# A change to a kernel

A Trainium2 kernel in raw Bass for eight cores. Each change is traced through the code before it is run; then its result is given, and at the end why.

## The inputs

From the reference program:

~~~python
kernel_name = 'mk_prb_d1_jaxref_1024_d5003a'
def setup_inputs(seed: int = 0):
    np.random.seed(seed)
    _w = jnp.asarray
    def _L0_attn_setup():
        import jax, jax.numpy as jnp
        import numpy as np
        N_HEAD = 16
        GAMMA_MIN = 0.9
        GAMMA_MAX = 0.999
        GN_EPS = 1e-05
        def _gammas(n_head):
            lo = float(np.log(1.0 - GAMMA_MAX))
            hi = float(np.log(1.0 - GAMMA_MIN))
            return 1.0 - jnp.exp(jnp.linspace(lo, hi, n_head, dtype=jnp.float32))
        key = jax.random.key(seed)
        ks = jax.random.split(key, 5)
        B, T, C = (2, 2048, 1024)
        scale = 0.02
        return {'x': jax.random.normal(ks[0], (B, T, C), dtype=jnp.float32), 'wq': jax.random.normal(ks[1], (C, C), dtype=jnp.float32) * scale, 'wk': jax.random.normal(ks[2], (C, C), dtype=jnp.float32) * scale, 'wv': jax.random.normal(ks[3], (C, C), dtype=jnp.float32) * scale, 'wo': jax.random.normal(ks[4], (C, C), dtype=jnp.float32) * scale, 'gn_w': jnp.ones((C,), dtype=jnp.float32), 'gn_b': jnp.zeros((C,), dtype=jnp.float32)}
    _L0_attn_in = _L0_attn_setup()
    def _L0_ffn_setup():
        import jax, jax.numpy as jnp
        import numpy as np
        DIM = 1024
        HIDDEN = 3072
        SCALE = 1.0 / 127.0
        def _dequant(w_int, dtype):
            return w_int.astype(dtype) * jnp.asarray(SCALE, dtype)
        key = jax.random.key(seed)
        k_x, k_g, k_u, k_d = jax.random.split(key, 4)
        x = jax.random.normal(k_x, (4, 2048, DIM), dtype=jnp.float32)
        w_gate = jax.random.randint(k_g, (HIDDEN, DIM), -127, 128, dtype=jnp.int32)
        w_up = jax.random.randint(k_u, (HIDDEN, DIM), -127, 128, dtype=jnp.int32)
        w_down = jax.random.randint(k_d, (DIM, HIDDEN), -127, 128, dtype=jnp.int32)
        return {'x': x, 'w_gate': w_gate, 'w_up': w_up, 'w_down': w_down}
    _L0_ffn_in = _L0_ffn_setup()
    _d = {
        "L0_attn_x": _L0_attn_in["x"],
        "L0_attn_wq": _L0_attn_in["wq"],
        "L0_attn_wk": _L0_attn_in["wk"],
        "L0_attn_wv": _L0_attn_in["wv"],
        "L0_attn_wo": _L0_attn_in["wo"],
        "L0_attn_gn_w": _L0_attn_in["gn_w"],
        "L0_attn_gn_b": _L0_attn_in["gn_b"],
        "L0_ffn_w_gate": _L0_ffn_in["w_gate"],
        "L0_ffn_w_up": _L0_ffn_in["w_up"],
        "L0_ffn_w_down": _L0_ffn_in["w_down"],
    }
    _x0 = _d["L0_attn_x"]
    _d["L0_attn_x"] = jax.random.normal(jax.random.fold_in(jax.random.key(seed), 1), (32, 2048, 1024), dtype=_x0.dtype)
    del _x0
    return _d
~~~

## The kernel

This version passes the check below. Parts that the changes do not touch are left out, as marked.

~~~python
import numpy as np
import ml_dtypes
from contextlib import ExitStack
import concourse.bass as bass
import concourse.mybir as mybir
from concourse.bass_utils import run_bass_kernel_spmd
F32 = mybir.dt.float32
BF16 = mybir.dt.bfloat16
I32 = mybir.dt.int32
AF = mybir.ActivationFunctionType
ALU = mybir.AluOpType
B, T, C, H, D, FF = 32, 2048, 1024, 16, 64, 3072
NCORES = 8
BSEQ = B // NCORES
NC4 = 4
NU = 16
NP = 32
NF = BSEQ * NC4
NW = 12
R = 5
NJ = 16
L_FM = 12
NCL = 3
PAIRS = (0, 2, 4, 6, 8, 12, 14, 10)
K_ORDER = tuple(j + i for j in PAIRS for i in range(2))
SUM_ORDER = (0, 1, 2, 3, 4, 5, 6, 12, 7, 13, 8, 14, 9, 15, 10, 11)
COMBINED = ((0, 2, 4), (1, 3, 5), (6, 7))
N_AT = {q: n for n, q in enumerate((0, 2, 4, 1, 3, 5, 6, 7))}
LN_EPS = 1e-5
GN_EPS = 1e-5
INV127 = 1.0 / 127.0
CONSTS = (("ident", [128, 128], BF16), ("dq", [128, 1024], F32), ("dk", [128, 1024], F32),
          ("mask", [128, 128], F32), ("gm", [128, 1024], F32), ("g128", [128, 8], F32),
          ("bd64", [128, 128], F32), ("av32", [128, 128], F32), ("mhalf", [128, 16], F32),
          ("gnw", [128, 8], F32), ("gnb", [128, 8], F32))
def _gammas():
    lo = float(np.log(1.0 - 0.999))
    hi = float(np.log(1.0 - 0.9))
    lin = np.linspace(lo, hi, H, dtype=np.float32)
    return (1.0 - np.exp(lin.astype(np.float64)))
def make_consts():
    g = _gammas()
    i = np.arange(128, dtype=np.float64)
    dq = np.zeros((128, 8, 128), dtype=np.float32)
    dk = np.zeros((128, 8, 128), dtype=np.float32)
    gm = np.zeros((128, 8, 128), dtype=np.float32)
    g128 = np.zeros((128, 8), dtype=np.float32)
    bd = np.zeros((128, 128), dtype=np.float32)
    for half in range(2):
        rows = slice(64 * half, 64 * half + 64)
        bd[rows, rows] = 1.0 / 64.0
        for pr in range(8):
            h = 2 * pr + half
            dq[rows, pr] = (g[h] ** i).astype(np.float32)
            dk[rows, pr] = (g[h] ** (-i)).astype(np.float32)
            gm[rows, pr, rows] = np.float32(g[h] ** 128)
            g128[rows, pr] = np.float32(g[h] ** 128)
    mask = np.triu(np.ones((128, 128), dtype=np.float32))
    return dict(dq=dq.reshape(128, 1024), dk=dk.reshape(128, 1024), gm=gm.reshape(128, 1024),
                g128=g128, bd64=bd, mask=mask,
                av32=np.tile(np.eye(32, dtype=np.float32) / 8.0, (4, 4)),
                mhalf=np.full((128, 16), -0.5, dtype=np.float32),
                ident=np.eye(128, dtype=np.float32).astype(ml_dtypes.bfloat16))
# ... lines 64 to 84 left out
def d_pe0(f):
    return 15 * min(f, NCL) + 21 * max(0, f - NCL)
def d_ev0(f):
    return 8 * min(f, NCL) + 14 * max(0, f - NCL)
def build_nc():
    nc = bass.Bass("TRN2", target_bir_lowering=False)
    dram = {}
    dram["x"] = nc.dram_tensor("x", [BSEQ * NC4, 4, 128, C], F32, kind="ExternalInput").ap()
    dram["xq"] = nc.dram_tensor("xq", [BSEQ * NC4, 4, 128, C], F32, kind="ExternalInput").ap()
    dram["wa"] = nc.dram_tensor("wa", [12, 128, 2048], F32, kind="ExternalInput").ap()
    dram["wgu"] = nc.dram_tensor("wgu", [NW, 128, 4096], I32, kind="ExternalInput").ap()
    dram["wd"] = nc.dram_tensor("wd", [6, 128, 4096], I32, kind="ExternalInput").ap()
    dram["wo"] = nc.dram_tensor("wo", [2, 128, 4096], F32, kind="ExternalInput").ap()
    for nm, shp, dt in CONSTS:
        dram[nm] = nc.dram_tensor(nm, shp, dt, kind="ExternalInput").ap()
    dram["out"] = nc.dram_tensor("out", [BSEQ * NC4, 4, 128, C], F32, kind="ExternalOutput").ap()
    for nm, n in (("s_a", 6), ("s_gu", NW), ("s_d", 8), ("s_n", 14)):
        dram[nm] = nc.dram_tensor(nm, [n, 128, 4096], BF16, kind="Internal").ap()
    with ExitStack() as ctx:
        def S(name, shape, dt):
            return ctx.enter_context(nc.sbuf_tensor("sb_" + name, shape, dt))
        xn = S("xn", [128, 4 * 4096], BF16)
        yt = S("yt", [128, 4 * 4096], BF16)
        ha = S("ha", [128, 24 * 512], BF16)
        ring = [S(f"ring{i}", [128, 4096], BF16) for i in range(R)]
        sums = S("sums", [128, 3 * 4096], BF16)
        xt = [S(f"xt{i}", [128, 1024], F32) for i in range(4)]
        xtm = [S(f"xtm{i}", [128, 1024], BF16) for i in range(2)]
        cst = {nm: S(nm, shp, dt) for nm, shp, dt in CONSTS}
        ul = S("ul", [128, 1024], F32)
        ut = [S(f"ut{i}", [128, 384], F32) for i in range(2)]
        rt = [S(f"rt{i}", [128, 384], BF16) for i in range(2)]
        rl = [S(f"rl{i}", [128, 1024], BF16) for i in range(2)]
        silu = [S(f"silu{i}", [128, 512], F32) for i in range(2)]
        st6 = S("st6", [128, 96], F32)
        lnw = S("lnw", [128, 32], F32)
        lnr = S("lnr", [128, 32], F32)
        lnq = S("lnq", [128, 16], F32)
        lnp = S("lnp", [128, 48], F32)
        gst = S("gst", [128, 192], F32)
        gmv = S("gmv", [128, 16], F32)
        gr = S("gr", [128, 16], F32)
        gs = S("gs", [128, 32], F32)
        ab = S("ab", [128, 24], F32)
        vt2 = S("vt2", [128, 1024], BF16)
        ident = cst["ident"]
        qh = [ha[:, 4096 + 512 * i:4096 + 512 * (i + 1)] for i in range(4)]
        kh = [ha[:, 6144 + 512 * i:6144 + 512 * (i + 1)] for i in range(2)]
        vt = [ha[:, 7168:8192], ha[:, 8192:9216], vt2[:]]
        ktm = [ha[:, 9216 + 512 * i:9216 + 512 * (i + 1)] for i in range(2)]
        at = [ha[:, 10240 + 1024 * i:10240 + 1024 * (i + 1)] for i in range(2)]
        pb = [ctx.enter_context(nc.psum_tensor(f"pb{i}", [128, 512], F32)) for i in range(8)]
        def sem(name):
            return ctx.enter_context(nc.semaphore(name))
        c_in = {nm: sem("c_" + nm) for nm, _, _ in CONSTS}
        c_rest = {nm: sem("c_rest_" + nm) for nm in ("dq", "dk", "gm")}
# ... lines 141 to 150 left out
        v_pe, q_pe, k_pe, t_pe, s_pe, kv_pe, y_pe, l_pe = (
            sem(n) for n in ("v_pe", "q_pe", "k_pe", "t_pe", "s_pe", "kv_pe", "y_pe", "l_pe"))
        g_pe, u_pe, d_pe, gm_pe = (sem(n) for n in ("g_pe", "u_pe", "d_pe", "gm_pe"))
        v_ev, t_ev, y_ev, g_ev, cast_a, na_ev = (
            sem(n) for n in ("v_ev", "t_ev", "y_ev", "g_ev", "cast_a", "na_ev"))
        q_ev, k_ev, s_ev, st_ev, bn_ev, h_ev, d_ev, ln_v, gn_v, z_ev, x_ev, s52_ev, s1_ev = (
            sem(n) for n in ("q_ev", "k_ev", "s_ev", "st_ev", "bn_ev", "h_ev", "d_ev", "ln_v", "gn_v", "z_ev",
                             "x_ev", "s52_ev", "s1_ev"))
        nv_ev = sem("nv_ev")
        r_ev, aff, ln_p, gn_p, yap, cast_p = (sem(n) for n in ("r_ev", "aff", "ln_p", "gn_p", "yap", "cast_p"))
# ... lines 161 to 173 left out
        def piece(j):
            b = piece_at[j]
            t = yt[:, 4096 * b:4096 * (b + 1)] if b < 4 else xn[:, 4096 * (b - 2):4096 * (b - 1)]
            return t.bitcast(F32)
        def piece_to(j):
            hf, part, kind = j // 6, j // 3 % 2, j % 3
            t = ring[kind][:] if hf == 0 else sums[:, 4096 * kind:4096 * (kind + 1)]
            return t.rearrange("p (k n) -> p k n", k=8)[:, :, 256 * part:256 * part + 256]
        def proj_w(kind, s, hf):
            i = ("v", "q", "k").index(kind)
            return ring[slot_of[(kind, s, 0)]][:] if hf == 0 else sums[:, 4096 * i:4096 * (i + 1)]
        def proj_in(kind, s, hf):
            return landed[(kind, s, 0)] if hf == 0 else (s_in[("v", "q", "k").index(kind)], 16 * s)
        def d_block(f, q, a, c):
            slot = ring[slot_of[("d", f, q)]]
            return slot[:].rearrange("p (j a c n) -> p j a c n", j=2, a=2, c=2)[:, :, a, c, :]
# ... lines 190 to 197 left out
        def wait_n_out(e, n):
            if n > 1:
                e.wait_ge(n_st[n % 2], 16 * (1 + n % 2) * (n // 2))
            else:
                e.wait_ge(a_st, 96)
                e.wait_ge(v_pe, 2 * NU)
                e.wait_ge(k_pe, NP)
                if n == 1:
                    e.wait_ge(r_ev, 2 * NP)
        def a_tile(f, m):
            if m < 24:
                return ha[:, 512 * m:512 * (m + 1)]
            o = 4096 * (f % NC4) + 512 * (m - 24)
            return yt[:, o:o + 512]
        def xn_at(c, kc):
            return xn[:, 4096 * c + 512 * kc:4096 * c + 512 * (kc + 1)]
        def quad(t, g):
            return t[:].rearrange("p (k g f) -> p k g f", k=8, g=4)[:, :, g, :]
        def a_ln_chunk(s, c):
            if s == 0:
                return c + 1 if c < 3 else None
            return 4 * s + 3 if c == 1 else None
        def f_ln_chunk(f):
            s, i = divmod(f, NC4)
            return 4 * (s + 1) + i - 1 if i > 0 and s + 1 < BSEQ else None
        def sync_program(e):
            def load_x(key, mt):
                kind, n = key
                i = xjob[key]
                if i > 0:
                    before, m = jobs[i - 1]
                    if before == "ln":
                        e.wait_ge(aff, 4 * m + mt + 1)
                    else:
                        e.wait_ge(out_st[mt], 16 * (m + 1))
                e.dma_start(out=xt[mt][:], in_=dram["xq" if kind == "ln" else "x"][n, mt]).then_inc(x_in[mt], 16)
            def const(nm):
                e.dma_start(out=cst[nm][:], in_=dram[nm]).then_inc(c_in[nm], 16)
            def const_first(nm):
                e.dma_start(out=cst[nm][:, 0:256], in_=dram[nm][:, 0:256]).then_inc(c_in[nm], 16)
            def const_rest(nm):
                e.dma_start(out=cst[nm][:, 256:1024], in_=dram[nm][:, 256:1024]).then_inc(c_rest[nm], 16)
            def raw(j):
                if j >= 6:
                    before = max(i for i in range(j) if piece_at[i] == piece_at[j])
                    e.wait_ge(*cast_of[before])
                e.dma_start(out=piece(j), in_=dram["wa"][j]).then_inc(raw_in[j], 16)
            def wait_released(key):
                kind, a, b = key
# ... lines 247 to 285 left out
            def sums_load(s, kind):
                e.wait_ge(d_pe, d_pe0(4 * s - 1) + (3, 12, 15)[kind])
                e.dma_start(out=sums[:, 4096 * kind:4096 * (kind + 1)],
                            in_=dram["s_a"][3 + kind]).then_inc(s_in[kind], 16)
# ... lines 290 to 302 left out
            raw(2)
            const_first("dk")
            const("mask")
            const("g128")
            const_first("gm")
            raw(3)
            load_x(("ln", 1), 0)
# ... lines 310 to 355 left out
        def gpsimd_program(e):
            def cast(j):
                e.wait_ge(raw_in[j], 16)
                e.tensor_copy(piece_to(j), piece(j).rearrange("p (k n) -> p k n", k=8)).then_inc(cast_p, 1)
            def stage(i):
                if i < NW:
                    dst, src, done = dram["s_gu"][i], dram["wgu"][i], staged_gu[i]
                else:
                    q = i - NW
                    src = dram["wo"][q - 5] if q in (5, 6) else dram["wd"][min(q, 5)]
                    dst, done = dram["s_d"][q], staged_d[q]
                e.dma_start(out=dst.rearrange("p (a n) -> a p n", a=4),
                            in_=src.rearrange("p (a n) -> a p n", a=4)).then_inc(done, 16)
            def ln_scale(n):
                e.wait_ge(ln_v, 23 * n + 23)
                e.tensor_tensor(lnp[:, 32:48], lnp[:, 16:32], cst["mhalf"][:], ALU.pow).then_inc(ln_p, 1)
                e.wait_ge(ln_p, n + 1)
            def ln_apply(n, mt):
                e.wait_ge(x_in[mt], 16 * (xjob[("ln", n)] + 1))
                if 4 * n + mt >= 2:
                    e.wait_ge(x_ev, 4 * n + mt - 1)
                for g in range(4):
                    i = 4 * mt + g
                    m = e.tensor_scalar(quad(xtm[mt % 2], g), quad(xt[mt], g), lnp[:, i:i + 1],
                                        lnp[:, 32 + i:33 + i], ALU.add, ALU.mult)
                m.then_inc(aff, 1)
            def state(s, p):
                c, pr = divmod(p, 8)
                pg = NP * s + p
                gmp = cst["gm"][:, 128 * pr:128 * (pr + 1)]
                if pg == 0:
                    e.wait_ge(c_in["gm"], 16)
                elif pg == 2:
                    e.wait_ge(c_rest["gm"], 16)
                e.wait_ge(st_ev, 4 * pg + 3)
                if pg >= 2:
                    e.wait_ge(y_pe, pg - 1)
                e.tensor_tensor(rt[p % 2][:].rearrange("p (s n) -> p s n", s=3),
                                ut[p % 2][:].rearrange("p (s n) -> p s n", s=3),
                                gmp.unsqueeze(1).to_broadcast([128, 3, 128]), ALU.mult).then_inc(r_ev, 1)
                e.wait_ge(st_ev, 4 * pg + 4)
                e.tensor_tensor(rl[c % 2][:, 128 * pr:128 * (pr + 1)], ul[:, 128 * pr:128 * (pr + 1)],
                                gmp, ALU.mult).then_inc(r_ev, 1)
            e.wait_ge(c_in["mhalf"], 16)
            ln_scale(0)
            for mt in range(4):
                ln_apply(0, mt)
            staged = 0
            for s in range(BSEQ):
# ... lines 405 to 425 left out
                        ln_apply(n, 3)
                state(s, NP - 2)
                state(s, NP - 1)
                while s == 0 and staged < NW + 8:
                    stage(staged)
                    staged += 1
                e.wait_ge(gn_v, 17 * s + 14)
                e.tensor_tensor(gs[:, 24:32], gs[:, 16:24], cst["mhalf"][:, 0:8], ALU.pow).then_inc(gn_p, 1)
                e.wait_ge(gn_v, 17 * s + 17)
                for c in range(NC4):
# ... lines 436 to 455 left out
        def scalar_program(e):
            def cast(j):
                e.wait_ge(raw_in[j], 16)
                e.activation(piece_to(j), piece(j).rearrange("p (k n) -> p k n", k=8),
                             AF.Copy).then_inc(cast_a, 1)
            def evac_v(s, u, i):
                ug = NU * s + u
                e.wait_ge(v_pe, 2 * ug + i + 1)
                e.activation(vt[ug % 3][:, 512 * i:512 * (i + 1)], pb[i][:], AF.Copy).then_inc(v_ev, 1)
            def evac_t(s, p):
                e.wait_ge(t_pe, NP * s + p + 1)
                e.activation(ktm[p % 2], pb[3][:], AF.Copy).then_inc(t_ev, 1)
            def evac_y(s, p):
                e.wait_ge(y_pe, NP * s + p + 1)
                e.activation(yt[:, 512 * p:512 * (p + 1)], pb[7][:], AF.Copy).then_inc(y_ev, 1)
            def negate(f, q):
                n = N_AT[q]
# ... lines 473 to 525 left out
        def vector_program(e):
# ... lines 527 to 531 left out
            def ln_sums(n):
# ... lines 533 to 541 left out
                e.wait_ge(ln_v, v0 + 19)
                e.tensor_add(lnr[:, 16:32].unsqueeze(2), w[:, :, 0:1], w[:, :, 1:2]).then_inc(ln_v, 1)
            def ln_params(n):
                v0 = 23 * n
                e.wait_ge(l_pe, n + 1)
                e.wait_ge(aff, 4 * n)
                e.tensor_scalar(lnp[:, 0:16], pb[3][:, 0:16], -1.0, 0.0, ALU.mult, ALU.add).then_inc(ln_v, 1)
                e.wait_ge(ln_v, v0 + 21)
                e.tensor_mul(lnq[:], lnp[:, 0:16], lnp[:, 0:16]).then_inc(ln_v, 1)
                e.wait_ge(ln_v, v0 + 22)
                e.scalar_tensor_tensor(lnp[:, 16:32], pb[3][:, 16:32], LN_EPS, lnq[:],
                                       ALU.add, ALU.subtract).then_inc(ln_v, 1)
            def turn(n, mt):
                c = n % NC4
                e.wait_ge(aff, 4 * n + mt + 1)
                if n in (2, 3) and mt == 0:
                    e.wait_ge(*cast_of[n + 2])
                    e.wait_ge(*cast_of[n + 7])
                e.transpose(xn[:, 4096 * c:4096 * (c + 1)].rearrange("p (k t) -> p k t", k=8)[
                    :, :, 128 * mt:128 * (mt + 1)], xtm[mt % 2][:].rearrange("p (k t) -> p k t", k=8)
                    ).then_inc(x_ev, 1)
            def evac_q(s, p):
                pr = p % 8
                if s == 0 and p in (0, 2):
                    e.wait_ge((c_in if p == 0 else c_rest)["dq"], 16)
                e.wait_ge(q_pe, NP * s + p + 1)
                e.tensor_mul(qh[p % 4].rearrange("p (s t) -> p s t", s=4),
                             pb[2 if p % 2 == 0 else 1][:].rearrange("p (s t) -> p s t", s=4),
                             cst["dq"][:, 128 * pr:128 * (pr + 1)].unsqueeze(1).to_broadcast([128, 4, 128])
                             ).then_inc(q_ev, 1)
            def evac_k(s, p):
                pr = p % 8
                if s == 0 and p in (0, 2):
                    e.wait_ge((c_in if p == 0 else c_rest)["dk"], 16)
                e.wait_ge(k_pe, NP * s + p + 1)
                e.tensor_mul(kh[p % 2].rearrange("p (s t) -> p s t", s=4),
                             pb[0 if p % 2 == 0 else 2][:].rearrange("p (s t) -> p s t", s=4),
                             cst["dk"][:, 128 * pr:128 * (pr + 1)].unsqueeze(1).to_broadcast([128, 4, 128])
                             ).then_inc(k_ev, 1)
            def evac_s(s, p):
                if s == 0 and p == 0:
                    e.wait_ge(c_in["mask"], 16)
                e.wait_ge(s_pe, NP * s + p + 1)
                for hh in range(2):
                    e.tensor_mul(at[p % 2][:, 512 * hh:512 * (hh + 1)].rearrange("p (s t) -> p s t", s=4),
                                 pb[5 + hh][:].rearrange("p (s t) -> p s t", s=4),
                                 cst["mask"][:].unsqueeze(1).to_broadcast([128, 4, 128])).then_inc(s_ev, 1)
            def state(s, p):
                pg = NP * s + p
                pr = p % 8
                if s == 0 and p == 0:
                    e.wait_ge(c_in["g128"], 16)
                if p < 8:
                    e.wait_ge(z_ev, 2 * s + 1)
                e.wait_ge(kv_pe, pg + 1)
                if pg >= 2:
                    e.wait_ge(r_ev, 2 * pg - 3)
                last = ul[:, 128 * pr:128 * (pr + 1)]
                for k in range(4):
                    if k > 0:
                        e.wait_ge(st_ev, 4 * pg + k)
                    src = last if k == 0 else ut[p % 2][:, 128 * (k - 1):128 * k]
                    dst = last if k == 3 else ut[p % 2][:, 128 * k:128 * (k + 1)]
                    e.scalar_tensor_tensor(dst, src, cst["g128"][:, pr:pr + 1], pb[4][:, 128 * k:128 * (k + 1)],
                                           ALU.mult, ALU.add).then_inc(st_ev, 1)
            def y_stats(s, p):
                c, pr = divmod(p, 8)
                o = 24 * pr + 6 * c
                e.wait_ge(y_ev, NP * s + p + 1)
                e.bn_stats(gst[:, o:o + 6], yt[:, 512 * p:512 * (p + 1)]).then_inc(bn_ev, 1)
# ... lines 612 to 679 left out
            for s in range(BSEQ):
                if s > 0:
                    e.wait_ge(r_ev, 2 * NP * s)
                    e.wait_ge(n_st[1], 32 * 4)
                e.memset(ul[:], 0.0).then_inc(z_ev, 1)
                e.memset(rl[1][:], 0.0).then_inc(z_ev, 1)
                for u in range(NU):
                    c, g = divmod(u, 4)
                    n = a_ln_chunk(s, c)
# ... lines 689 to 703 left out
                    evac_k(s, 2 * u)
                    if n is not None and g == (2 if n == 1 else 1):
                        ln_params(n)
                    evac_q(s, 2 * u + 1)
                    if u > 0:
                        state(s, 2 * u - 1)
                    evac_s(s, 2 * u)
                    if n == 1:
                        if g == 1:
                            ln_stats(n, 1)
# ... lines 714 to 737 left out
                for f in range(NC4 * s, NC4 * s + NC4):
                    n = f_ln_chunk(f)
                    i = f % NC4
                    for fm in range(24):
                        if i == 0 and fm == 1:
                            state(s, NP - 2)
                            evac_s(s, NP - 1)
                        if i == 0 and fm == 3:
                            state(s, NP - 1)
# ... lines 747 to 824 left out
        def tensor_program(e):
            def ln_mean(n):
                e.wait_ge(ln_v, 23 * n + 20)
                e.matmul(pb[3][:, 0:32], cst["av32"][:], lnr[:], start=True, stop=True).then_inc(l_pe, 1)
# ... lines 829 to 838 left out
            def proj_qk(kind, s, p, bank, done):
                c, pr = divmod(p, 8)
                w = proj_w(kind, s, pr // 4)
                for kc in range(8):
                    o = 512 * kc + 128 * (pr % 4)
                    m = e.matmul(pb[bank][:], w[:, o:o + 128], xn_at(c, kc), start=kc == 0, stop=kc == 7)
                m.then_inc(done, 1)
            def ret_t(s, p):
                e.wait_ge(k_ev, NP * s + p + 1)
                e.wait_ge(t_ev, NP * s + p)
                k = kh[p % 2]
                for b in range(4):
                    m = e.matmul(pb[3][:, 128 * b:128 * (b + 1)], k[:, 128 * b:128 * (b + 1)], ident[:],
                                 start=True, stop=True)
                m.then_inc(t_pe, 1)
            def ret_kv(s, p):
                pg = NP * s + p
                e.wait_ge(t_ev, pg + 1)
                e.wait_ge(st_ev, 4 * pg)
                v = vt[(pg // 2) % 3]
                for b in range(4):
                    m = e.matmul(pb[4][:, 128 * b:128 * (b + 1)], ktm[p % 2][:, 128 * b:128 * (b + 1)],
                                 v[:, 256 * b + 128 * (p % 2):256 * b + 128 * (p % 2) + 128],
                                 start=True, stop=True)
                m.then_inc(kv_pe, 1)
            def ret_cross(s, p):
                pg = NP * s + p
                c, pr = divmod(p, 8)
                e.wait_ge(y_ev, pg)
                e.wait_ge(z_ev, 2 * s + 2)
                e.wait_ge(r_ev, 2 * pg + 1)
                q = qh[p % 4]
                for b in range(4):
                    st = rl[(c + 1) % 2][:, 128 * pr:128 * (pr + 1)] if b == 0 else \
                        rt[p % 2][:, 128 * (b - 1):128 * b]
                    e.matmul(pb[7][:, 128 * b:128 * (b + 1)], st, q[:, 128 * b:128 * (b + 1)],
                             start=b == 0, stop=False, skip_group_check=True)
            def ret_inner(s, p):
                pg = NP * s + p
                e.wait_ge(s_ev, 2 * pg + 2)
                v = vt[(pg // 2) % 3]
                for b in range(4):
                    for hh in range(2):
                        o = 256 * b + 128 * (p % 2) + 64 * hh
                        m = e.matmul(pb[7][64 * hh:64 * hh + 64, 128 * b:128 * (b + 1)], v[:, o:o + 64],
                                     at[p % 2][:, 512 * hh + 128 * b:512 * hh + 128 * (b + 1)],
                                     start=False, stop=b == 3, skip_group_check=True)
                m.then_inc(y_pe, 1)
            def ret_s(s, p):
                pg = NP * s + p
                e.wait_ge(k_ev, pg + 1)
                e.wait_ge(q_ev, pg + 1)
                e.wait_ge(s_ev, 2 * pg)
                k = kh[p % 2]
                q = qh[p % 4]
                for b in range(4):
                    for hh in range(2):
                        part = slice(64 * hh, 64 * hh + 64)
                        m = e.matmul(pb[5 + hh][:, 128 * b:128 * (b + 1)], k[part, 128 * b:128 * (b + 1)],
                                     q[part, 128 * b:128 * (b + 1)], start=True, stop=True)
                m.then_inc(s_pe, 1)
            def retention(s, p):
                if 1 <= p <= NP:
                    ret_kv(s, p - 1)
                if p >= 2:
                    ret_cross(s, p - 2)
                if p < NP:
                    e.wait_ge(ln_v, 23 * l_done)
                    ret_t(s, p)
                if p >= 2:
                    ret_inner(s, p - 2)
                if p < NP:
                    ret_s(s, p)
            e.wait_ge(c_in["av32"], 16)
            ln_mean(0)
            l_done = 1
            e.wait_ge(c_in["ident"], 16)
            for s in range(BSEQ):
                for u in range(NU):
# ... lines 918 to 940 left out
                    proj_qk("q", s, 2 * u, 2, q_pe)
                    if n is not None and g == (2 if n == 1 else 1):
                        e.wait_ge(t_ev, 2 * ug)
                        ln_mean(n)
                        l_done += 1
                    e.wait_ge(v_ev, 2 * ug + 1)
                    if s == 0 and c == 0:
                        e.wait_ge(*cast_of[3 * g + 2])
                    elif c == 0 and g % 2 == 0:
                        e.wait_ge(*proj_in("k", s, g // 2))
                    proj_qk("k", s, 2 * u, 0, k_pe)
                    e.wait_ge(v_ev, 2 * ug + 2)
                    proj_qk("q", s, 2 * u + 1, 1, q_pe)
                    if u == 0 and s > 0:
                        e.wait_ge(d_ev, d_ev0(4 * s))
                    retention(s, 2 * u)
                    e.wait_ge(q_ev, 2 * ug + 1)
                    proj_qk("k", s, 2 * u + 1, 2, k_pe)
                for f in range(NC4 * s, NC4 * s + NC4):
                    i = f % NC4
                    for fm in range(24):
                        w, m2 = divmod(fm, 2)
                        for t, done in ((0, g_pe), (1, u_pe)):
# ... lines 964 to 988 left out
                            if i == 0:
                                if tile == 1:
                                    retention(s, NP - 1)
                                elif tile == 4:
                                    retention(s, NP)
                                elif tile == 7:
                                    retention(s, NP + 1)
                                elif tile == 14:
                                    e.wait_ge(t_ev, NP * (s + 1))
                                    e.wait_ge(c_in["bd64"], 16)
                                    e.wait_ge(gn_v, 17 * s + 11)
                                    e.matmul(pb[3][:, 0:16], cst["bd64"][:], gr[:], start=True,
                                             stop=True).then_inc(gm_pe, 1)
                    def plain(q):
                        e.wait_ge(*landed[("d", f, q)])
# ... lines 1004 to 1048 left out
                                         stop=step > 4 and 8 * half + pos == 15, skip_group_check=True)
                        return m
                    if i == 0:
                        e.wait_ge(st_ev, 4 * NP * (s + 1))
                        e.wait_ge(s_ev, 2 * NP * (s + 1))
                        e.wait_ge(y_ev, NP * (s + 1))
                    else:
                        e.wait_ge(d_ev, d_ev0(f))
                    if f < NCL:
                        e.wait_ge(ln_v, 23 * l_done)
                        if i == 0:
                            e.wait_ge(gn_v, 17 * s + 12)
# ... lines 1061 to 1086 left out
def _slabs(wT, cols):
    k, n = wT.shape
    a = wT.reshape(k // 128, 128, n // cols, cols).transpose(2, 1, 0, 3)
    return np.ascontiguousarray(a.reshape(n // cols, 128, (k // 128) * cols))
def _quads(wT):
    k, n = wT.shape
    a = wT.reshape(k // 512, 4, 128, n).transpose(0, 2, 1, 3)
    return np.ascontiguousarray(a.reshape(k // 512, 128, 4 * n))
# ... lines 1095 to 1111 left out
    for core in range(NCORES):
# ... lines 1113 to 1119 left out
~~~

## The check

Each version is built for the chip and then run in the instruction-level simulator with its race detector on. The run must end, and the outputs must be finite and agree with the reference within bounds. A version can fail by a data race, a semaphore race, a deadlock, NaN or inf, wrong values, a read of memory that it has not written, or a refusal by the build. The simulator fills memory that was never written with NaN and refuses most reads of bytes that still belong to an earlier tile.

## Change 1, to the kernel above

~~~diff
--- before.py
+++ after.py
@@ -29,8 +29,8 @@
 LN_EPS = 1e-5
 GN_EPS = 1e-5
 INV127 = 1.0 / 127.0
-CONSTS = (("ident", [128, 128], BF16), ("dq", [128, 1024], F32), ("dk", [128, 1024], F32),
-          ("mask", [128, 128], F32), ("gm", [128, 1024], F32), ("g128", [128, 8], F32),
+CONSTS = (("ident", [128, 128], BF16), ("dq", [128, 2048], F32), ("dk", [128, 2048], F32),
+          ("mask", [128, 256], F32), ("gm", [128, 1024], F32), ("g256", [128, 8], F32),
           ("bd64", [128, 128], F32), ("av32", [128, 128], F32), ("mhalf", [128, 16], F32),
           ("gnw", [128, 8], F32), ("gnb", [128, 8], F32))
 def _gammas():
@@ -40,11 +40,11 @@
     return (1.0 - np.exp(lin.astype(np.float64)))
 def make_consts():
     g = _gammas()
-    i = np.arange(128, dtype=np.float64)
-    dq = np.zeros((128, 8, 128), dtype=np.float32)
-    dk = np.zeros((128, 8, 128), dtype=np.float32)
+    i = np.arange(256, dtype=np.float64)
+    dq = np.zeros((128, 8, 256), dtype=np.float32)
+    dk = np.zeros((128, 8, 256), dtype=np.float32)
     gm = np.zeros((128, 8, 128), dtype=np.float32)
-    g128 = np.zeros((128, 8), dtype=np.float32)
+    g256 = np.zeros((128, 8), dtype=np.float32)
     bd = np.zeros((128, 128), dtype=np.float32)
     for half in range(2):
         rows = slice(64 * half, 64 * half + 64)
@@ -53,11 +53,12 @@
             h = 2 * pr + half
             dq[rows, pr] = (g[h] ** i).astype(np.float32)
             dk[rows, pr] = (g[h] ** (-i)).astype(np.float32)
-            gm[rows, pr, rows] = np.float32(g[h] ** 128)
-            g128[rows, pr] = np.float32(g[h] ** 128)
-    mask = np.triu(np.ones((128, 128), dtype=np.float32))
-    return dict(dq=dq.reshape(128, 1024), dk=dk.reshape(128, 1024), gm=gm.reshape(128, 1024),
-                g128=g128, bd64=bd, mask=mask,
+            gm[rows, pr, rows] = np.float32(g[h] ** 256)
+            g256[rows, pr] = np.float32(g[h] ** 256)
+    tri = np.triu(np.ones((128, 128), dtype=np.float32))
+    mask = np.ascontiguousarray(np.concatenate([tri, np.ones_like(tri)], axis=1))
+    return dict(dq=dq.reshape(128, 2048), dk=dk.reshape(128, 2048), gm=gm.reshape(128, 1024),
+                g256=g256, bd64=bd, mask=mask,
                 av32=np.tile(np.eye(32, dtype=np.float32) / 8.0, (4, 4)),
                 mhalf=np.full((128, 16), -0.5, dtype=np.float32),
                 ident=np.eye(128, dtype=np.float32).astype(ml_dtypes.bfloat16))
@@ -112,28 +113,29 @@
         xtm = [S(f"xtm{i}", [128, 1024], BF16) for i in range(2)]
         cst = {nm: S(nm, shp, dt) for nm, shp, dt in CONSTS}
         ul = S("ul", [128, 1024], F32)
-        ut = [S(f"ut{i}", [128, 384], F32) for i in range(2)]
-        rt = [S(f"rt{i}", [128, 384], BF16) for i in range(2)]
-        rl = [S(f"rl{i}", [128, 1024], BF16) for i in range(2)]
+        ut = [S(f"ut{i}", [128, 128], F32) for i in range(2)]
+        rt = [S(f"rt{i}", [128, 128], BF16) for i in range(2)]
+        rl = S("rl", [128, 1024], BF16)
         silu = [S(f"silu{i}", [128, 512], F32) for i in range(2)]
         st6 = S("st6", [128, 96], F32)
         lnw = S("lnw", [128, 32], F32)
         lnr = S("lnr", [128, 32], F32)
-        lnq = S("lnq", [128, 16], F32)
         lnp = S("lnp", [128, 48], F32)
         gst = S("gst", [128, 192], F32)
         gmv = S("gmv", [128, 16], F32)
         gr = S("gr", [128, 16], F32)
         gs = S("gs", [128, 32], F32)
         ab = S("ab", [128, 24], F32)
-        vt2 = S("vt2", [128, 1024], BF16)
         ident = cst["ident"]
         qh = [ha[:, 4096 + 512 * i:4096 + 512 * (i + 1)] for i in range(4)]
         kh = [ha[:, 6144 + 512 * i:6144 + 512 * (i + 1)] for i in range(2)]
-        vt = [ha[:, 7168:8192], ha[:, 8192:9216], vt2[:]]
+        vt = [ha[:, 7168:8192], ha[:, 8192:9216], ha[:, 2048:3072]]
         ktm = [ha[:, 9216 + 512 * i:9216 + 512 * (i + 1)] for i in range(2)]
         at = [ha[:, 10240 + 1024 * i:10240 + 1024 * (i + 1)] for i in range(2)]
+        ao = [ha[:, 3072 + 512 * i:3584 + 512 * i] for i in range(2)]
         pb = [ctx.enter_context(nc.psum_tensor(f"pb{i}", [128, 512], F32)) for i in range(8)]
+        t_out = pb[3][:].bitcast(BF16)[:, 0:512]
+        kv_out = [pb[3][:, 256 + 128 * k:384 + 128 * k] for k in range(2)]
         def sem(name):
             return ctx.enter_context(nc.semaphore(name))
         c_in = {nm: sem("c_" + nm) for nm, _, _ in CONSTS}
@@ -209,6 +211,8 @@
                 return ha[:, 512 * m:512 * (m + 1)]
             o = 4096 * (f % NC4) + 512 * (m - 24)
             return yt[:, o:o + 512]
+        def r_at(s, p):
+            return 2 * NP * s + (p + 1 if p < 2 else 2 * p - 1)
         def xn_at(c, kc):
             return xn[:, 4096 * c + 512 * kc:4096 * c + 512 * (kc + 1)]
         def quad(t, g):
@@ -234,9 +238,11 @@
             def const(nm):
                 e.dma_start(out=cst[nm][:], in_=dram[nm]).then_inc(c_in[nm], 16)
             def const_first(nm):
-                e.dma_start(out=cst[nm][:, 0:256], in_=dram[nm][:, 0:256]).then_inc(c_in[nm], 16)
+                w = 256 if nm == "gm" else 512
+                e.dma_start(out=cst[nm][:, 0:w], in_=dram[nm][:, 0:w]).then_inc(c_in[nm], 16)
             def const_rest(nm):
-                e.dma_start(out=cst[nm][:, 256:1024], in_=dram[nm][:, 256:1024]).then_inc(c_rest[nm], 16)
+                w = 256 if nm == "gm" else 512
+                e.dma_start(out=cst[nm][:, w:], in_=dram[nm][:, w:]).then_inc(c_rest[nm], 16)
             def raw(j):
                 if j >= 6:
                     before = max(i for i in range(j) if piece_at[i] == piece_at[j])
@@ -303,7 +309,7 @@
             raw(2)
             const_first("dk")
             const("mask")
-            const("g128")
+            const("g256")
             const_first("gm")
             raw(3)
             load_x(("ln", 1), 0)
@@ -387,15 +393,19 @@
                     e.wait_ge(c_in["gm"], 16)
                 elif pg == 2:
                     e.wait_ge(c_rest["gm"], 16)
-                e.wait_ge(st_ev, 4 * pg + 3)
+                e.wait_ge(st_ev, 2 * pg + 1)
                 if pg >= 2:
                     e.wait_ge(y_pe, pg - 1)
-                e.tensor_tensor(rt[p % 2][:].rearrange("p (s n) -> p s n", s=3),
-                                ut[p % 2][:].rearrange("p (s n) -> p s n", s=3),
-                                gmp.unsqueeze(1).to_broadcast([128, 3, 128]), ALU.mult).then_inc(r_ev, 1)
-                e.wait_ge(st_ev, 4 * pg + 4)
-                e.tensor_tensor(rl[c % 2][:, 128 * pr:128 * (pr + 1)], ul[:, 128 * pr:128 * (pr + 1)],
-                                gmp, ALU.mult).then_inc(r_ev, 1)
+                e.tensor_tensor(rt[p % 2][:], ut[p % 2][:], gmp, ALU.mult).then_inc(r_ev, 1)
+                if p >= 2:
+                    last_state(s, p - 2)
+            def last_state(s, p):
+                pg = NP * s + p
+                o = 128 * (p % 8)
+                e.wait_ge(st_ev, 2 * pg + 2)
+                e.wait_ge(y_pe, pg + 1)
+                e.tensor_tensor(rl[:, o:o + 128], ul[:, o:o + 128], cst["gm"][:, o:o + 128],
+                                ALU.mult).then_inc(r_ev, 1)
             e.wait_ge(c_in["mhalf"], 16)
             ln_scale(0)
             for mt in range(4):
@@ -426,6 +436,8 @@
                         ln_apply(n, 3)
                 state(s, NP - 2)
                 state(s, NP - 1)
+                last_state(s, NP - 2)
+                last_state(s, NP - 1)
                 while s == 0 and staged < NW + 8:
                     stage(staged)
                     staged += 1
@@ -464,7 +476,7 @@
                 e.activation(vt[ug % 3][:, 512 * i:512 * (i + 1)], pb[i][:], AF.Copy).then_inc(v_ev, 1)
             def evac_t(s, p):
                 e.wait_ge(t_pe, NP * s + p + 1)
-                e.activation(ktm[p % 2], pb[3][:], AF.Copy).then_inc(t_ev, 1)
+                e.activation(ktm[p % 2], t_out, AF.Copy).then_inc(t_ev, 1)
             def evac_y(s, p):
                 e.wait_ge(y_pe, NP * s + p + 1)
                 e.activation(yt[:, 512 * p:512 * (p + 1)], pb[7][:], AF.Copy).then_inc(y_ev, 1)
@@ -547,9 +559,9 @@
                 e.wait_ge(aff, 4 * n)
                 e.tensor_scalar(lnp[:, 0:16], pb[3][:, 0:16], -1.0, 0.0, ALU.mult, ALU.add).then_inc(ln_v, 1)
                 e.wait_ge(ln_v, v0 + 21)
-                e.tensor_mul(lnq[:], lnp[:, 0:16], lnp[:, 0:16]).then_inc(ln_v, 1)
+                e.tensor_mul(lnr[:, 0:16], lnp[:, 0:16], lnp[:, 0:16]).then_inc(ln_v, 1)
                 e.wait_ge(ln_v, v0 + 22)
-                e.scalar_tensor_tensor(lnp[:, 16:32], pb[3][:, 16:32], LN_EPS, lnq[:],
+                e.scalar_tensor_tensor(lnp[:, 16:32], pb[3][:, 16:32], LN_EPS, lnr[:, 0:16],
                                        ALU.add, ALU.subtract).then_inc(ln_v, 1)
             def turn(n, mt):
                 c = n % NC4
@@ -565,44 +577,46 @@
                 if s == 0 and p in (0, 2):
                     e.wait_ge((c_in if p == 0 else c_rest)["dq"], 16)
                 e.wait_ge(q_pe, NP * s + p + 1)
-                e.tensor_mul(qh[p % 4].rearrange("p (s t) -> p s t", s=4),
-                             pb[2 if p % 2 == 0 else 1][:].rearrange("p (s t) -> p s t", s=4),
-                             cst["dq"][:, 128 * pr:128 * (pr + 1)].unsqueeze(1).to_broadcast([128, 4, 128])
+                e.tensor_mul(qh[p % 4].rearrange("p (s t) -> p s t", s=2),
+                             pb[2 if p % 2 == 0 else 1][:].rearrange("p (s t) -> p s t", s=2),
+                             cst["dq"][:, 256 * pr:256 * (pr + 1)].unsqueeze(1).to_broadcast([128, 2, 256])
                              ).then_inc(q_ev, 1)
             def evac_k(s, p):
                 pr = p % 8
                 if s == 0 and p in (0, 2):
                     e.wait_ge((c_in if p == 0 else c_rest)["dk"], 16)
                 e.wait_ge(k_pe, NP * s + p + 1)
-                e.tensor_mul(kh[p % 2].rearrange("p (s t) -> p s t", s=4),
-                             pb[0 if p % 2 == 0 else 2][:].rearrange("p (s t) -> p s t", s=4),
-                             cst["dk"][:, 128 * pr:128 * (pr + 1)].unsqueeze(1).to_broadcast([128, 4, 128])
+                e.tensor_mul(kh[p % 2].rearrange("p (s t) -> p s t", s=2),
+                             pb[0 if p % 2 == 0 else 2][:].rearrange("p (s t) -> p s t", s=2),
+                             cst["dk"][:, 256 * pr:256 * (pr + 1)].unsqueeze(1).to_broadcast([128, 2, 256])
                              ).then_inc(k_ev, 1)
             def evac_s(s, p):
                 if s == 0 and p == 0:
                     e.wait_ge(c_in["mask"], 16)
                 e.wait_ge(s_pe, NP * s + p + 1)
                 for hh in range(2):
-                    e.tensor_mul(at[p % 2][:, 512 * hh:512 * (hh + 1)].rearrange("p (s t) -> p s t", s=4),
-                                 pb[5 + hh][:].rearrange("p (s t) -> p s t", s=4),
-                                 cst["mask"][:].unsqueeze(1).to_broadcast([128, 4, 128])).then_inc(s_ev, 1)
+                    e.tensor_mul(at[p % 2][:, 512 * hh:512 * (hh + 1)].rearrange("p (s t) -> p s t", s=2),
+                                 pb[5 + hh][:].rearrange("p (s t) -> p s t", s=2),
+                                 cst["mask"][:].unsqueeze(1).to_broadcast([128, 2, 256])).then_inc(s_ev, 1)
+                e.tensor_mul(ao[p % 2].rearrange("p (s t) -> p s t", s=4),
+                             pb[4][:].rearrange("p (s t) -> p s t", s=4),
+                             cst["mask"][:, 0:128].unsqueeze(1).to_broadcast([128, 4, 128])).then_inc(s_ev, 1)
             def state(s, p):
                 pg = NP * s + p
                 pr = p % 8
                 if s == 0 and p == 0:
-                    e.wait_ge(c_in["g128"], 16)
+                    e.wait_ge(c_in["g256"], 16)
                 if p < 8:
                     e.wait_ge(z_ev, 2 * s + 1)
                 e.wait_ge(kv_pe, pg + 1)
-                if pg >= 2:
-                    e.wait_ge(r_ev, 2 * pg - 3)
+                if p >= 2:
+                    e.wait_ge(r_ev, r_at(s, p - 2))
                 last = ul[:, 128 * pr:128 * (pr + 1)]
-                for k in range(4):
+                for k in range(2):
                     if k > 0:
-                        e.wait_ge(st_ev, 4 * pg + k)
-                    src = last if k == 0 else ut[p % 2][:, 128 * (k - 1):128 * k]
-                    dst = last if k == 3 else ut[p % 2][:, 128 * k:128 * (k + 1)]
-                    e.scalar_tensor_tensor(dst, src, cst["g128"][:, pr:pr + 1], pb[4][:, 128 * k:128 * (k + 1)],
+                        e.wait_ge(st_ev, 2 * pg + 1)
+                    src, dst = (last, ut[p % 2][:]) if k == 0 else (ut[p % 2][:], last)
+                    e.scalar_tensor_tensor(dst, src, cst["g256"][:, pr:pr + 1], kv_out[k],
                                            ALU.mult, ALU.add).then_inc(st_ev, 1)
             def y_stats(s, p):
                 c, pr = divmod(p, 8)
@@ -682,7 +696,7 @@
                     e.wait_ge(r_ev, 2 * NP * s)
                     e.wait_ge(n_st[1], 32 * 4)
                 e.memset(ul[:], 0.0).then_inc(z_ev, 1)
-                e.memset(rl[1][:], 0.0).then_inc(z_ev, 1)
+                e.memset(rl[:], 0.0).then_inc(z_ev, 1)
                 for u in range(NU):
                     c, g = divmod(u, 4)
                     n = a_ln_chunk(s, c)
@@ -704,9 +718,9 @@
                     evac_k(s, 2 * u)
                     if n is not None and g == (2 if n == 1 else 1):
                         ln_params(n)
-                    evac_q(s, 2 * u + 1)
                     if u > 0:
                         state(s, 2 * u - 1)
+                    evac_q(s, 2 * u + 1)
                     evac_s(s, 2 * u)
                     if n == 1:
                         if g == 1:
@@ -739,8 +753,9 @@
                     n = f_ln_chunk(f)
                     i = f % NC4
                     for fm in range(24):
+                        if i == 0 and fm == 0:
+                            state(s, NP - 2)
                         if i == 0 and fm == 1:
-                            state(s, NP - 2)
                             evac_s(s, NP - 1)
                         if i == 0 and fm == 3:
                             state(s, NP - 1)
@@ -844,71 +859,75 @@
                     m = e.matmul(pb[bank][:], w[:, o:o + 128], xn_at(c, kc), start=kc == 0, stop=kc == 7)
                 m.then_inc(done, 1)
             def ret_t(s, p):
-                e.wait_ge(k_ev, NP * s + p + 1)
-                e.wait_ge(t_ev, NP * s + p)
+                pg = NP * s + p
+                e.wait_ge(k_ev, pg + 1)
+                e.wait_ge(t_ev, pg)
+                e.wait_ge(st_ev, 2 * pg)
                 k = kh[p % 2]
                 for b in range(4):
-                    m = e.matmul(pb[3][:, 128 * b:128 * (b + 1)], k[:, 128 * b:128 * (b + 1)], ident[:],
-                                 start=True, stop=True)
+                    m = e.transpose(t_out[:, 128 * b:128 * (b + 1)], k[:, 128 * b:128 * (b + 1)], ident[:])
                 m.then_inc(t_pe, 1)
             def ret_kv(s, p):
                 pg = NP * s + p
+                e.wait_ge(ln_v, 23 * l_done)
                 e.wait_ge(t_ev, pg + 1)
-                e.wait_ge(st_ev, 4 * pg)
+                e.wait_ge(st_ev, 2 * pg)
                 v = vt[(pg // 2) % 3]
                 for b in range(4):
-                    m = e.matmul(pb[4][:, 128 * b:128 * (b + 1)], ktm[p % 2][:, 128 * b:128 * (b + 1)],
+                    m = e.matmul(kv_out[b // 2], ktm[p % 2][:, 128 * b:128 * (b + 1)],
                                  v[:, 256 * b + 128 * (p % 2):256 * b + 128 * (p % 2) + 128],
-                                 start=True, stop=True)
+                                 start=b % 2 == 0, stop=b % 2 == 1, skip_group_check=True)
                 m.then_inc(kv_pe, 1)
             def ret_cross(s, p):
                 pg = NP * s + p
                 c, pr = divmod(p, 8)
                 e.wait_ge(y_ev, pg)
                 e.wait_ge(z_ev, 2 * s + 2)
-                e.wait_ge(r_ev, 2 * pg + 1)
+                e.wait_ge(r_ev, r_at(s, p))
                 q = qh[p % 4]
-                for b in range(4):
-                    st = rl[(c + 1) % 2][:, 128 * pr:128 * (pr + 1)] if b == 0 else \
-                        rt[p % 2][:, 128 * (b - 1):128 * b]
-                    e.matmul(pb[7][:, 128 * b:128 * (b + 1)], st, q[:, 128 * b:128 * (b + 1)],
+                for b in range(2):
+                    st = rl[:, 128 * pr:128 * (pr + 1)] if b == 0 else rt[p % 2][:]
+                    e.matmul(pb[7][:, 256 * b:256 * (b + 1)], st, q[:, 256 * b:256 * (b + 1)],
                              start=b == 0, stop=False, skip_group_check=True)
             def ret_inner(s, p):
                 pg = NP * s + p
-                e.wait_ge(s_ev, 2 * pg + 2)
+                e.wait_ge(s_ev, 3 * pg + 3)
                 v = vt[(pg // 2) % 3]
                 for b in range(4):
                     for hh in range(2):
                         o = 256 * b + 128 * (p % 2) + 64 * hh
-                        m = e.matmul(pb[7][64 * hh:64 * hh + 64, 128 * b:128 * (b + 1)], v[:, o:o + 64],
-                                     at[p % 2][:, 512 * hh + 128 * b:512 * hh + 128 * (b + 1)],
+                        i = 512 * hh + 128 * b if b % 2 == 0 else 256 * hh + 64 * (b - 1)
+                        w, a = (256, at[p % 2][:, i:i + 256]) if b % 2 == 0 else (128, ao[p % 2][:, i:i + 128])
+                        m = e.matmul(pb[7][64 * hh:64 * hh + 64, 128 * b:128 * b + w], v[:, o:o + 64], a,
                                      start=False, stop=b == 3, skip_group_check=True)
                 m.then_inc(y_pe, 1)
-            def ret_s(s, p):
+            def score(p, hh, b):
+                part = slice(64 * hh, 64 * hh + 64)
+                w = 256 if b % 2 == 0 else 128
+                bank, o = (pb[5 + hh], 128 * b) if b % 2 == 0 else (pb[4], 256 * hh + 64 * (b - 1))
+                return e.matmul(bank[:, o:o + w], kh[p % 2][part, 128 * b:128 * (b + 1)],
+                                qh[p % 4][part, 128 * b:128 * b + w], start=True, stop=True)
+            def ret_s_first(s, p):
                 pg = NP * s + p
                 e.wait_ge(k_ev, pg + 1)
                 e.wait_ge(q_ev, pg + 1)
-                e.wait_ge(s_ev, 2 * pg)
-                k = kh[p % 2]
-                q = qh[p % 4]
-                for b in range(4):
-                    for hh in range(2):
-                        part = slice(64 * hh, 64 * hh + 64)
-                        m = e.matmul(pb[5 + hh][:, 128 * b:128 * (b + 1)], k[part, 128 * b:128 * (b + 1)],
-                                     q[part, 128 * b:128 * (b + 1)], start=True, stop=True)
+                e.wait_ge(s_ev, 3 * pg)
+                for hh, b in ((0, 0), (1, 0), (0, 1), (1, 2), (0, 3)):
+                    score(p, hh, b)
+            def ret_s_second(s, p):
+                for hh, b in ((1, 1), (0, 2), (1, 3)):
+                    m = score(p, hh, b)
                 m.then_inc(s_pe, 1)
             def retention(s, p):
-                if 1 <= p <= NP:
-                    ret_kv(s, p - 1)
                 if p >= 2:
                     ret_cross(s, p - 2)
                 if p < NP:
-                    e.wait_ge(ln_v, 23 * l_done)
+                    ret_s_first(s, p)
                     ret_t(s, p)
                 if p >= 2:
                     ret_inner(s, p - 2)
                 if p < NP:
-                    ret_s(s, p)
+                    ret_s_second(s, p)
             e.wait_ge(c_in["av32"], 16)
             ln_mean(0)
             l_done = 1
@@ -941,6 +960,7 @@
                     proj_qk("q", s, 2 * u, 2, q_pe)
                     if n is not None and g == (2 if n == 1 else 1):
                         e.wait_ge(t_ev, 2 * ug)
+                        e.wait_ge(st_ev, 2 * (2 * ug - 1))
                         ln_mean(n)
                         l_done += 1
                     e.wait_ge(v_ev, 2 * ug + 1)
@@ -949,6 +969,8 @@
                     elif c == 0 and g % 2 == 0:
                         e.wait_ge(*proj_in("k", s, g // 2))
                     proj_qk("k", s, 2 * u, 0, k_pe)
+                    if u > 0:
+                        ret_kv(s, 2 * u - 1)
                     e.wait_ge(v_ev, 2 * ug + 2)
                     proj_qk("q", s, 2 * u + 1, 1, q_pe)
                     if u == 0 and s > 0:
@@ -956,6 +978,7 @@
                     retention(s, 2 * u)
                     e.wait_ge(q_ev, 2 * ug + 1)
                     proj_qk("k", s, 2 * u + 1, 2, k_pe)
+                    ret_kv(s, 2 * u)
                 for f in range(NC4 * s, NC4 * s + NC4):
                     i = f % NC4
                     for fm in range(24):
@@ -989,12 +1012,15 @@
                             if i == 0:
                                 if tile == 1:
                                     retention(s, NP - 1)
+                                elif tile == 3:
+                                    ret_kv(s, NP - 1)
                                 elif tile == 4:
                                     retention(s, NP)
                                 elif tile == 7:
                                     retention(s, NP + 1)
                                 elif tile == 14:
                                     e.wait_ge(t_ev, NP * (s + 1))
+                                    e.wait_ge(st_ev, 2 * NP * (s + 1))
                                     e.wait_ge(c_in["bd64"], 16)
                                     e.wait_ge(gn_v, 17 * s + 11)
                                     e.matmul(pb[3][:, 0:16], cst["bd64"][:], gr[:], start=True,
@@ -1049,8 +1075,8 @@
                                          stop=step > 4 and 8 * half + pos == 15, skip_group_check=True)
                         return m
                     if i == 0:
-                        e.wait_ge(st_ev, 4 * NP * (s + 1))
-                        e.wait_ge(s_ev, 2 * NP * (s + 1))
+                        e.wait_ge(st_ev, 2 * NP * (s + 1))
+                        e.wait_ge(s_ev, 3 * NP * (s + 1))
                         e.wait_ge(y_ev, NP * (s + 1))
                     else:
                         e.wait_ge(d_ev, d_ev0(f))
~~~

### Trace

1. Hunks in order.
- `CONSTS` and `make_consts`: `dq`/`dk` become 2048 wide, `mask` becomes `[tri, ones]` at 256 wide, and `g128` becomes `g256`. `gm` now holds g^256.
- SBUF: `ut`, `rt` and `rl` shrink; `lnq` and `vt2` go. `vt[2]` moves to `ha[:, 2048:3072]` and `ao` to `ha[:, 3072:4096]`. `t_out` and `kv_out` both lie in `pb[3]`.
- `r_at` is new. `const_first`/`const_rest` split at 512 for `dq`/`dk`.
- Pool: `state` makes one `rt`, and `last_state` is deferred by two pairs.
- Scalar: `evac_t` reads `t_out`.
- Vector: `ln_params` uses `lnr` as scratch. The evacs use 256-token blocks, and `evac_s` adds a third product from `pb[4]`. `state` has two steps. One `rl` memset remains, and `evac_q` and `state(NP - 2)` change position.
- PE: transposes, accumulated kv, split scores, and `ret_kv` at new places. Waits on `st_ev` and `s_ev` are recounted.

2. Space, in bytes per partition. `xn`+`yt` 65536, `ha` 24576, ring 40960, `sums` 24576, `xt` 16384, `xtm` 4096: 176128. Constants: 256+8192+8192+1024+4096+32+512+512+64+32+32 = 22944, giving 199072. `ul` 4096, `ut` 1024, `rt` 512, `rl` 2048, `silu` 4096: 210848. `st6` 384, `lnw` and `lnr` 128 each, `lnp` 192, `gst` 768, `gmv` 64, `gr` 64, `gs` 128, `ab` 96: 212800. The Trainium skill's SBUF page leaves about 208 KiB, 212992 bytes. It fits.

3. Constants. The first DMA of 512 columns covers pr 0 and 1 at 256 each. Pair 2 waits for `c_rest`, whose slice is `w:`. `gm` keeps 256 for pr 0 and 1 at 128 each. The names match between `CONSTS`, `make_consts` and `const("g256")`.

4. Is the arithmetic right with 256-token blocks? The state is U = g256·U + K'V, with K' carrying g^-j. The cross term uses g^256·U with q·g^i, so the exponent is i+256-j. For the smallest gamma, 0.9, g^-255 is about 5e11, finite in bf16 and fp32. Masked scores stay finite before the product with 0. Key block b=0 meets 256 queries under `[tri, ones]`; b=1 meets its own 128 under `tri`. This is causal and complete.

5. Score layout. Even b goes to `pb[5 + hh]` at 0 or 256, width 256. Odd b goes to `pb[4]` at 256·hh+64(b-1): 0, 128, 256, 384. `ret_inner` reads `at` at 512·hh+128·b and `ao` at the same four offsets. Output columns are 0:256, 128:256, 256:512, 384:512. In `ret_cross`, b=0 starts the bank and b=1 overwrites columns whose bits are clear, so each inner product adds.

6. Do two row tiles collide in `pb[4]`? hh=0 reads rows 0-63 and hh=1 rows 64-127; the Trainium skill's PSUM page says concurrent writes from different row tiles into one bank collide. `ret_s_first` sends only (0,1) and (0,3) to `pb[4]`; `ret_s_second` sends (1,1) and (1,3). Between them `ret_t` issues four transposes over all 128 rows. The next pair's first scores wait for `s_ev` at 3·pg, after evacuation. In `pb[5]` and `pb[6]` each bank has one row tile. The suspicion closes on `ret_t(s, p)` between the halves.

7. Bank 3. `t_out` is bytes 0:1024, fp32 columns 0:256; `kv_out` is 256:384 and 384:512. The transpose output is bf16 like its input, with aligned even runs. kv group 0 (b=0,1) ends before b=2 starts group 1, so clearing bits harms no open sum. The data of group 0 stays.
Readers: `ret_kv(p)` waits `t_ev` pg+1 and `st_ev` 2pg. `ret_t(p+1)` waits `st_ev` 2(pg+1), so vector has finished kv. `ln_mean` waits `t_ev` 2ug and `st_ev` 2(2ug-1), which covers pair 2u-2; kv(2u-1) is issued later.

8. The `ln_v` wait left `retention`. Does `ret_t` overrun `ln_params`? In a unit with `ln_mean`, u is at least 1, so `ret_kv(s, 2 * u - 1)` waits `ln_v` 23·l_done before `retention(s, 2 * u)`. At s=0, u=0, `ret_t` waits `k_ev` 1, and that key comes from `xn`, which depends on `ln_v` 23 through pool's `ln_scale`. At later sequence starts the FFN-phase parameters precede `evac_k` in vector's program, though part of that loop is left out.

9. `r_ev`. p=0 gives 1, p=1 gives 2, p=2 gives 3 then 4, p=3 gives 5 then 6, and p=31 gives 61 then 62. The two tail calls give 63 and 64. `r_at` returns 1, 2, 3, 5, ..., 61: each `rt`. Sequence 1 starts from 64. Cross(p+8) needs `rl` from last(p), count 2p+4, and waits for 2p+15. Vector overwrites `ut` after `r_at(p-2)`. It overwrites the `ul` slice at p, whose pool read counts 2p-12, after 2p-5. `last_state` waits `y_pe` pg+1, so cross(p) has read the old slice.

10. Deadlock, middle unit u=5. PE: k(10), kv(9), q(11), `retention(10)`, k(11), kv(10). Vector: `evac_k(10)`, `state(9)`, `evac_q(11)`, `evac_s(10)`. kv(9) needs t(9), from the unit's earlier part. `state(9)` needs kv(9) and rt(7). `ret_t(10)` needs `st_ev` 20, from `state(9)`. With the old `evac_q(11)` first, q(11) is still issued before `retention`, so neither order ties a knot. cross(8) needs rt(8), before which pool's last(5) needs inner(5), already done. For odd pairs, `ret_t(2u-1)` needs `state(2u-2)` ahead of `evac_s(2u-1)` on vector; those main-loop lines are left out, and the printed FFN tail has that order.

11. Tail. `retention(31)` at tile 1 waits `st_ev` 62: `state(30)` sits at fm 0, and its kv(30) was issued at the end of unit 15. kv(31) is at tile 3, `state(31)` at fm 3. cross(31) at tile 7 waits for 61, which is rt(31), issued ahead of last(29). No cycle appears. Pool's last(31) waits for y(31), on which nothing in PE's tile 7 depends.

12. The new `ha` tenants: `vt[2]` is FFN tiles 4 and 5, `ao` is tiles 6 and 7. Could hidden-activation writes land before inner(31)? Tile 7 of the PE walk is fm 3's second product, and fm 4's products follow it. The Trainium skill's TensorE page says matmuls complete in order, so h for fm 4 comes after the last read. In the next sequence, v and score products follow the down products on PE, as with `vt[1]` at 8192. Other uses of `ha` 2048:4096 would lie in omitted lines.

13. Slots. `s_pe` is raised in `ret_s_second`, after inner(p-2), so `evac_s(p)` cannot overwrite `at`/`ao` early. `ktm[p % 2]` is rewritten only after t(p+2), behind kv(p). v(u) replaces units of u-3, whose inner(2u-5) came in unit u-1. `s_ev` counts are 3 per pair: 3pg, 3pg+3, 3·NP·(s+1), all matching.

14. `lnr[:, 0:16]` as scratch: `l_pe` says the mean matmul has read it, and `ln_v` v0+22 orders its use. `scalar_tensor_tensor` has one PSUM tensor input. `rl` memset waits `r_ev` 64s, and last(31) waited for all y.

15. Left out in part are `n_out`, the scalar order and buffer aliases; a stale `rl[i]` or old `st_ev` count there would matter, but none is printed. The riskiest new access is `pb[4]` shared by both row tiles, closed by `ret_t` between score halves; next is `pb[3]` shared by transpose, kv and means, closed by the added `st_ev` waits. The forecast is that the version passes.

Verdict before the run: it passes the check (chance of passing: 80 in 100).

### Result

The version failed with a data race.

~~~text
PsumBankConflict: PSUM bank conflict (core 0): PE WRITE(pb4) and the earlier PE WRITE(pb4) both use PSUM bank 4, partitions 0-31, and nothing orders them: the earlier instruction is PE instruction #62 and engine PE is only synchronized with PE instructions through #49. PSUM collision: two Tensor Engine matmuls from different row tiles (stationary operands at SBUF partitions 0 and 64, tiling mode 64x128) write the same PSUM bank quadrant (partitions 0-127 and 0-127) without ordering. The PE array runs different row tiles of one tiling mode concurrently; on trn2 this is NRT error 1004 (PSUM_COLLISION) at 4 or more fp32 columns per matmul and silently wrong sums at 1-2 columns.
Prior Instruction I-10729 :  PE Matmult out=[dt.float32@pb4_set+128:[[512, 128], [1, 128]]] in=[dt.bfloat16@sb_ha_set+4480:[[12288, 64], [1, 128]], dt.bfloat16@sb_ha_set+6528:[[12288, 64], [1, 128]]] start_tensor_calc=True stop_tensor_calc=True tile_size=(64, 128) tile_position=(0, 0) 
Current Instruction I-10737 :  PE Matmult out=[dt.float32@pb4_set+256:[[512, 128], [1, 128]]] in=[dt.bfloat16@sb_ha_set+790656:[[12288, 64], [1, 128]], dt.bfloat16@sb_ha_set+792704:[[12288, 64], [1, 128]]] start_tensor_calc=True stop_tensor_calc=True tile_size=(64, 128) tile_position=(64, 0) 
~~~

## Trying a fix

The message names two writes of `pb4` for pair 0: the earlier, PE #62, is `score(p, 0, 3)` at column 128 from rows 0-63; the current one is `score(p, 1, 1)` at column 256 from rows 64-127. PE is synchronized only through #49. Counting back, #58 to #62 are the scores of `ret_s_first` and #50 to #57 the eight matmuls of `q(1)`, so #49 ends `k(0)`, reached through `k_ev`. The change put odd blocks of both halves in `pb4` and parted them by `ret_t` alone; issue order waits for no completion. The repair can make PE wait for an increment after #62. `t_pe`, raised by the last transpose, serves, and a wait in `ret_s_second` leaves `ret_inner` free to issue first. `pb[5]` and `pb[6]` each take one row tile.

~~~diff
--- before.py
+++ after.py
@@ -916,4 +916,5 @@
                     score(p, hh, b)
             def ret_s_second(s, p):
+                e.wait_ge(t_pe, NP * s + p + 1)
                 for hh, b in ((1, 1), (0, 2), (1, 3)):
                     m = score(p, hh, b)
~~~

Pair p raises `t_pe` to `NP * s + p + 1` in `ret_t`, already issued when the new wait comes, so the wait cannot form a cycle. It orders both hh=0 writes of `pb4` before the hh=1 writes; the next pair is held by `s_ev` at 3·pg. No count or space changes. The remaining risk is a second fault hidden by this early stop, chiefly in bank 3 or in left-out users of `ha`, which weighs modestly. Chance of passing: 85 in 100.

The patched version passed the check.

The run confirms that the wait on `t_pe` closes the race and that no second fault lay behind it; the patched version was not run on a chip. The patch cures the fault and keeps the change, giving up only issue of the second score half before the transposes complete. An increment on `score(p, 0, 3)`, with the wait placed on that count, should also serve; it was not run. The cause's "parted them by `ret_t` alone" holds for pairs 0 and 1; from p=2 `ret_inner` also stands between.

## Why change 1 failed

The deciding rule is in the message and was cited in step 6: matmuls from different row tiles of one tiling mode may not write one bank quadrant at once, and software must synchronise them. Before the change, hh=0 scores went only to `pb[5]` and hh=1 scores only to `pb[6]`, while `pb[4]` took kv products over all 128 rows. The message gives error 1004 at 4 or more fp32 columns per matmul, and these writes have 128; if the two overlap on a chip, the run would end with that error. Whether the transposes already keep them apart in time was not tested.

The trace in hindsight. Step 6 went wrong. It found the bank, both row tiles and the exact pairs, then closed "on `ret_t(s, p)` between the halves". It assumed that four transposes over all 128 rows separate the two tiles in time. Nothing cited supports that: the rule asks for synchronisation.

The printed code showed the gap. After `score(p, 0, 3)`, the waits before `score(p, 1, 1)` are on `k_ev`, `t_ev`, `st_ev` and, from p=2, the `s_ev` wait of `ret_inner`. Each counts Vector or Scalar work on results of matmuls or transposes that PE issued before (0,3). In the printed code of the failing version `t_pe` was waited for only by Scalar's `evac_t`.

Step 15 repeated the false closure. Step 10 left out the wait of `ret_s_first(10)` on `s_ev`, so its search for a cycle was incomplete, though the patched version shows no deadlock.

To carry over. When a change makes matmuls from two row tiles of one tiling mode write the same quadrant of a PSUM bank, look for a wait on a completion semaphore raised by the first tile's last write or after it, and met before the second tile's first, or for an explicit drain between them; full-array instructions issued in between are neither.
